# A change to a kernel

A Trainium2 kernel in raw Bass. Each change is traced through the code before it is run; then its result is given, and at the end why.

## The inputs

From the reference program:

~~~python
kernel_name = 'mk_early_fusion_d2_tok_img1024_r4_3a2726'
~~~

The reference program's inputs, by name, type and shape:

~~~text
x: float32 [16, 3, 128, 128]
txt: float32 [16, 77, 256]
L0_tok_W: float32 [256, 768]
L0_tok_b: float32 [256]
L0_attn_Wq: float32 [256, 256]
L0_attn_bq: float32 [256]
L0_attn_Wk: float32 [256, 256]
L0_attn_bk: float32 [256]
L0_attn_Wv: float32 [256, 256]
L0_attn_bv: float32 [256]
L0_attn_Wo: float32 [256, 256]
L0_attn_bo: float32 [256]
L0_ffn_gate_w: float32 [16, 256]
L0_ffn_e_bias: float32 [16]
L0_ffn_gate_proj: float32 [16, 128, 256]
L0_ffn_up_proj: float32 [16, 128, 256]
L0_ffn_down_proj: float32 [16, 256, 128]
L0_ffn_shared_gate_w: float32 [128, 256]
L0_ffn_shared_up_w: float32 [128, 256]
L0_ffn_shared_down_w: float32 [256, 128]
L1_attn_Wv: float32 [256, 256]
L1_attn_bv: float32 [256]
L1_attn_Wo: float32 [256, 256]
L1_attn_bo: float32 [256]
L1_ffn_w_gate: float32 [1024, 256]
L1_ffn_w_up: float32 [1024, 256]
L1_ffn_w_down: float32 [256, 1024]
~~~

## The kernel

This version passes the check below. Parts that the changes do not touch are left out, as marked.

~~~python
from contextlib import ExitStack
import numpy as np
import concourse.bass as bass
from concourse import mybir
ALU = mybir.AluOpType
ACT = mybir.ActivationFunctionType
AX = mybir.AxisListType
F32 = mybir.dt.float32
BF16 = mybir.dt.bfloat16
F16 = mybir.dt.float16
U32 = mybir.dt.uint32
P = 128
D = 256
KT = D // P
IMAGES = 16
PATCHES = 64
TEXT = 77
SEQ = PATCHES + TEXT
ROWS = IMAGES * SEQ
TILES = -(-ROWS // P)
PADDED = TILES * P
EMB_K = 768 // P
EMB_TILES = IMAGES * PATCHES // P
PAIR = 2
PASSES = TILES // PAIR
HEADS = 16
DH = D // HEADS
HH = HEADS // KT
REM = SEQ - P
HR = HH * REM
VC = 3 * DH + 1
# ... lines 32 to 34 left out
EXPERTS = 16
BRANCHES = EXPERTS + 1
INTER = 128
GROUPS = 4
TOPK = 4
CHUNK = 3 * P
CHUNKS = PADDED // CHUNK
# ... lines 42 to 45 left out
LN_EPS = 1e-5
LOWEST = -3.0e38
def for_each(eng, count, body):
    body(0)
    with eng.Fori(1, count) as i:
        body(i)
def steps(eng, step, peeled, lag):
    for tau in range(PAIR * peeled):
        step(tau, tau % PAIR)
    if peeled < PASSES:
        with eng.Fori(peeled, PASSES) as i:
            for u in range(PAIR):
                step(PAIR * i + u, u)
    for tau in range(TILES, TILES + lag):
        step(tau, tau % PAIR)
def exists(t):
    return not isinstance(t, int) or 0 <= t < TILES
def reuses(t, slots=PAIR):
    return not isinstance(t, int) or t >= slots
def is_first(i):
    return isinstance(i, int) and i == 0
class Chain:
    def __init__(self, eng, semaphore):
        self.eng, self.semaphore, self.base, self.n, self.per_pass = eng, semaphore, 0, 0, 0
# ... lines 70 to 74 left out
    def link(self, instruction):
        instruction.then_inc(self.semaphore, 1)
        self.n += 1
        self.eng.wait_ge(self.semaphore, self.base + self.n)
def fusion_kernel(nc, patches_t, txt, w_emb_t, b_emb, w_qkv, b_qkv, w_o0, b_o0, w_gate_t, e_bias,
# ... lines 80 to 82 left out
    with ctx:
        def sb(name, shape, dt=F32):
            return ctx.enter_context(nc.sbuf_tensor(name, shape, dt))
        def sem(name):
            return nc.alloc_semaphore(name=name)
# ... lines 88 to 90 left out
        v_dram = dram("v_dram", [PADDED, HEADS * VC], BF16)
        o_dram = dram("o_dram", [PADDED, D])
        h = sb("h", [P, TILES, D])
        qT = sb("qT", [P, KT, PADDED])
        kT = sb("kT", [P, KT, PADDED])
        stats = sb("stats", [P, TILES, 6])
        mean_var = sb("mean_var", [P, TILES, 2])
        rstd = sb("rstd", [P, TILES])
        shift = sb("shift", [P, TILES])
        expo = sb("expo", [P, TILES])
        ident = sb("ident", [P, P])
# ... lines 102 to 107 stand in the diff
        wgate_sb = sb("wgate_sb", [P, KT, EXPERTS])
        bqkv_sb = sb("bqkv_sb", [P, 3 * D])
# ... lines 110 to 112 left out
        ebias_sb = sb("ebias_sb", [P, EXPERTS])
        ffn_up_q = sb("ffn_up_q", [P, KT, 2 * INNER], BF16)
        ffn_down_q = sb("ffn_down_q", [P, IB, D], BF16)
        w_scale = sb("w_scale", [P, 3])
        cos_sb = sb("cos_sb", [P, TILES, 2 * DH])
        sin_sb = sb("sin_sb", [P, TILES, 2 * DH])
# ... lines 119 to 124 stand in the diff
        moe_up = BRANCHES * 2 * INTER
        region = sb("region", [P, 18600])
# ... lines 127 to 156 left out
        bank = [ctx.enter_context(nc.psum_tensor(f"bank{n}", [P, BANK], F32)) for n in range(8)]
        def col(t, n=1):
            return lambda x: x[:, bass.ds(t, 1), :].rearrange("p a c -> p (a c)")
        def tile_cols(x, t):
            return x[:, :, bass.ds(P * t, P)]
        def embed_phase():
# ... lines 163 to 182 left out
            with nc.Block() as block:
                @block.sync
                def _(sp):
# ... lines 186 to 192 left out
                    def body(i):
# ... lines 194 to 198 left out
                        for u in range(PAIR):
                            t = PAIR * i + u
                            sp.wait_ge(s_add, t + 1)
                            for j in range(2):
                                dst = h0_dram[bass.ds(SEQ * (2 * t + j), PATCHES), :]
                                sp.dma_start(dst, xn[PATCHES * j:PATCHES * (j + 1), u, :]).then_inc(s_st[u], 16)
                    for_each(sp, EMB_TILES // PAIR, body)
                    for u in range(PAIR):
                        sp.wait_ge(s_st[u], 16 * 2 * EMB_TILES // PAIR)
# ... lines 208 to 210 left out
                @block.gpsimd
                def _(pool):
# ... lines 213 to 219 stand in the diff
                    pool.dma_start(o_dram[ROWS:PADDED, :], zero[0:pad, :]).then_inc(s_pad, 16)
# ... lines 221 to 227 stand in the diff
                        act.dma_start(dst, src).then_inc(s_late, 16)
                    raw_up = ffn_raw[:, 0:KT * 2 * INNER].rearrange("p (k c) -> p k c", k=KT)
# ... lines 230 to 248 left out
                def _(pe):
                    pe.wait_ge(s_const, 16 * n_const)
                    def body(i):
                        for u in range(PAIR):
                            t = PAIR * i + u
                            pe.wait_ge(s_patch[u], 16 * i + 16)
                            if not is_first(i):
                                pe.wait_ge(s_add, t - 1)
                            for k in range(EMB_K):
                                mm = nc.tensor.matmul(bank[u][:, 0:D], patch[u][:, k, :], w_emb[:, k, :],
# ... lines 259 to 265 stand in the diff
                def _(dve):
                    dve.wait_ge(s_const, 16 * n_const)
                    def body(i):
                        for u in range(PAIR):
                            t = PAIR * i + u
                            dve.wait_ge(s_mm, t + 1)
                            if not is_first(i):
                                dve.wait_ge(s_st[u], 32 * i)
                            nc.vector.tensor_tensor(xn[:, u, :], bank[u][:, 0:D], bemb_sb[:, :], ALU.add).then_inc(s_add, 1)
# ... lines 275 to 290 left out
                    for g, (raw, q) in enumerate(parts):
                        chain.link(nc.vector.tensor_scalar(raw, raw, inverse[:, g:g + 1], ROUND, ALU.mult, ALU.add))
                        chain.link(nc.vector.tensor_scalar(raw, raw, ROUND, 1.0, ALU.subtract, ALU.min))
# ... lines 294 to 315 stand in the diff
            with nc.Block() as block:
                @block.vector
                def _(dve):
# ... lines 319 to 326 stand in the diff
                    raise_power(pool, 0, TILES, s_var, 1, s_rstd)
        def project_phase(layer):
            n = f"p{layer}_"
            s_xn, s_tx, s_xT = sem(n + "xn"), sem(n + "tx"), sem(n + "xT")
            s_qk, s_v = sem(n + "qk"), sem(n + "v")
            s_qkb, s_vb = sem(n + "qkb"), sem(n + "vb")
# ... lines 333 to 339 stand in the diff
            qk_rot = work[:, :, 4 * D:6 * D]
            v = work[:, :, 6 * D:7 * D]
            v_res = work[:, :, 7 * D:8 * D]
            w = wqkv_sb if layer == 0 else wv1_sb
            bias = bqkv_sb if layer == 0 else bv1_sb
# ... lines 345 to 351 stand in the diff
                return x.rearrange("p (h c) -> p h c", c=DH)
# ... lines 353 to 358 stand in the diff
                            if layer == 0:
                                pool.wait_ge(s_qkb, t + 1)
# ... lines 361 to 365 left out
                                c = c.unsqueeze(2).broadcast_to([P, 2, HEADS, DH])
                                nc.gpsimd.tensor_tensor(o, x, c, ALU.mult).then_inc(s_cos, 1)
# ... lines 368 to 380 stand in the diff
                    def step(tau, u):
                        t = tau
                        if exists(t):
                            if reuses(t):
                                act.wait_ge(s_tx, t - 1)
                            nc.scalar.activation(xn[:, u, :], col(t)(h), ACT.Identity, bias=shift[:, bass.ds(t, 1)],
                                                 scale=rstd[:, bass.ds(t, 1)]).then_inc(s_xn, 1)
                        t = tau - 1
                        if exists(t):
                            act.wait_ge(s_tx, t + 1)
                            if reuses(t):
                                act.wait_ge(s_v, t - 1)
                            nc.scalar.activation(xT[:, 1 - u, :], bank[1 - u][:, 0:D], ACT.Copy).then_inc(s_xT, 1)
# ... lines 394 to 406 stand in the diff
                                nc.scalar.activation(tile_cols(qT, t), src[:, 0:KT], ACT.Copy)
                                nc.scalar.activation(tile_cols(kT, t), src[:, KT:2 * KT], ACT.Copy).then_inc(s_qT, 1)
                            else:
                                nc.scalar.activation(tile_cols(qT, t), src, ACT.Copy, scale=0.5).then_inc(s_qT, 1)
                    steps(act, step, PEELED, TURN)
                @block.tensor
                def _(pe):
                    def step(tau, u):
# ... lines 415 to 448 left out
                def _(dve):
                    def step(tau, u):
                        t = tau - ROTATE
                        if exists(t) and layer == 0:
# ... lines 453 to 458 left out
                            for a in range(2):
                                for w2 in range(2):
                                    sw = s[:, a, :, w2].unsqueeze(1).broadcast_to([P, HEADS, DH // 2])
                                    last = nc.vector.tensor_tensor(o[:, a, :, :, w2], x[:, a, :, :, 1 - w2], sw, ALU.mult)
# ... lines 463 to 467 left out
                        if exists(t):
                            if layer == 0:
# ... lines 470 to 472 left out
                                nc.vector.tensor_tensor(qk[:, u, :], bank[4 + u][:, :], bias[:, 0:2 * D], ALU.add).then_inc(s_qkb, 1)
# ... lines 474 to 477 left out
                                    dve.wait_ge(s_tq, t - 1)
                            nc.vector.tensor_tensor(v[:, u, :], bank[2 + u][:, 0:D], bias[:, qk_cols:qk_cols + D], ALU.add).then_inc(s_vb, 1)
# ... lines 480 to 493 stand in the diff
            s_zero = sem(n + "zero")
# ... lines 495 to 507 left out
            s_chain, s_pchain = sem(n + "chain"), sem(n + "pchain")
            s_st = [sem(n + f"st{u}") for u in range(PAIR)]
# ... lines 510 to 538 left out
                    def body(i, last=False):
                        for u in range(PAIR):
                            b = PAIR * i + u
                            sp.wait_ge(s_r, b + 1)
                            if not last:
                                load(b + PAIR, u)
                            store(b, u)
# ... lines 546 to 591 left out
                    def body(i, last=False):
                        for u in range(PAIR):
                            last_keys(PAIR * i + u, u, is_first(i))
                            if not last:
                                masks(PAIR * i + PAIR + u, u, False)
                        for u in range(PAIR):
                            b = PAIR * i + u
                            last_rows(b, u, is_first(i), 2 * b)
# ... lines 600 to 809 left out
        def output_phase(layer):
            n = f"o{layer}_"
            slots = 2 * PAIR
# ... lines 813 to 819 stand in the diff
                @block.sync
                def _(sp):
                    def load(t, slot):
                        sp.dma_start(o_in[:, slot, :], o_dram[bass.ds(P * t, P), :]).then_inc(s_ld[slot], 16)
                    for t in range(slots):
                        load(t, t)
                    if layer == 0:
                        sp.dma_start(gu_sb, w_gu_t.rearrange("(k p) e c -> p k e c", p=P)).then_inc(s_moe, 16)
                        sp.dma_start(down_sb, w_down_t).then_inc(s_moe, 16)
# ... lines 829 to 831 left out
                            load(slots * i + u, u)
# ... lines 833 to 840 stand in the diff
                        t = tau
                        if exists(t):
                            nc.gpsimd.tensor_tensor(col(t)(h), col(t)(h), bo_sb[layer][:, :], ALU.add).then_inc(s_bias, 1)
                        t = tau - LAG + 1
                        if exists(t):
                            raise_power(pool, t, 1, s_var, t + 1, s_rstd)
                    steps(pool, step, 3, LAG)
                @block.tensor
                def _(pe):
                    def turn(t, u, slot, loaded):
                        pe.wait_ge(s_ld[slot], loaded)
                        if reuses(t):
                            pe.wait_ge(s_T, t - 1)
                        for k in range(KT):
                            mm = nc.tensor.transpose(bank[u][:, P * k:P * (k + 1)], o_in[:, slot, P * k:P * (k + 1)], ident[:, :])
                        mm.then_inc(s_t, 1)
# ... lines 857 to 878 left out
                def _(act):
                    def body(i):
                        for u in range(PAIR):
                            t = PAIR * i + u
                            act.wait_ge(s_t, t + 1)
                            if not is_first(i):
                                act.wait_ge(s_mm, t - 1)
                            nc.scalar.activation(xT[:, u, :], bank[u][:, 0:D], ACT.Copy).then_inc(s_T, 1)
                    for_each(act, PASSES, body)
                @block.vector
                def _(dve):
                    def step(tau, u):
                        t = tau
                        if exists(t):
# ... lines 893 to 1020 stand in the diff
                        tt(a2, four[:, :, 0:2], four[:, :, 2:4], ALU.max)
                        chain.link(tt(b2, four[:, :, 0:2], four[:, :, 2:4], ALU.min))
                        tt(top1, a2[:, :, 0], a2[:, :, 1], ALU.max)
                        tt(mid, a2[:, :, 0], a2[:, :, 1], ALU.min)
# ... lines 1025 to 1073 stand in the diff
            s_silu, s_prod, s_in, s_dn, s_y = (sem("m_" + x) for x in ("silu", "prod", "in", "dn", "y"))
            s_st, s_mv, s_var, s_rstd, s_shift = (sem("m_" + x) for x in ("stats", "mv", "var", "rstd", "shift"))
# ... lines 1076 to 1079 left out
            with nc.Block() as block:
                @block.gpsimd
                def _(pool):
                    sel0 = select[:, :, :]
                    pool.memset(sel0, 0.0).then_inc(s_sel, 1)
                    for a in range(3):
                        pool.wait_ge(s_sel, a + 1)
                        pool.affine_select(out=sel0, in_=sel0, compare_op=ALU.not_equal, fill=1.0, base=-EXPERTS * a,
                                           pattern=[[-1, EXPERTS], [0, P]], channel_multiplier=1).then_inc(s_sel, 1)
                    def powers(c):
                        raise_power(pool, 3 * c, 3, s_var, c + 1, s_rstd)
                    for_each(pool, CHUNKS, powers)
# ... lines 1092 to 1097 stand in the diff
                            e, n = order[s], BRANCHES * c + s
                            if e < EXPERTS:
# ... lines 1100 to 1127 left out
                def _(act):
                    def body(c):
                        for s in range(BRANCHES):
                            n = BRANCHES * c + s
                            act.wait_ge(s_g, n + 1)
                            if not (is_first(c) and s < 2):
                                act.wait_ge(s_prod, n - 1)
                            nc.scalar.activation(silu[:, s % 2, :], bank[s % 2][:, 0:CHUNK], ACT.Silu).then_inc(s_silu, 1)
                    for_each(act, CHUNKS, body)
                @block.vector
                def _(dve):
                    def body(c):
                        for s in range(BRANCHES):
# ... lines 1141 to 1155 left out
                            nc.vector.tensor_tensor(inter[:, s % 2, :], prod[:, s % 2, :], bank[4][:, 0:CHUNK], ALU.mult).then_inc(s_in, 1)
                        dve.wait_ge(s_dn, BRANCHES * c + BRANCHES)
                        for j in range(3):
                            t = 3 * c + j
                            nc.vector.tensor_tensor(col(t)(h), bank[5 + j][:, 0:D], col(t)(h), ALU.add).then_inc(s_y, 1)
# ... lines 1161 to 1172 stand in the diff
            s = {x: sem("f_" + x) for x in names}
            s_chain, s_sc, s_round = (sem("f_" + x) for x in ("chain", "sc", "round"))
            s_st = [sem(f"f_st{u}") for u in range(PAIR)]
            at = [0]
            def cut(n):
                at[0] += n
                return region[:, at[0] - n:at[0]]
            x_all = cut(TILES * D).rearrange("p (t c) -> p t c", c=D)
            q1 = cut(TILES * D // 2).bitcast(BF16).rearrange("p (t c) -> p t c", c=D)
            q1T = cut(TILES * D // 2).bitcast(BF16).rearrange("p (t c) -> p t c", c=D)
# ... lines 1183 to 1189 stand in the diff
            q2 = work[:, 0, INNER:2 * INNER].bitcast(BF16).rearrange("p (u c) -> p u c", u=PAIR)
            prod = work[:, 1, :].rearrange("p (u c) -> p u c", u=PAIR)
            BATCH = TILES // 3
            batches = TILES // BATCH
            LAG = 3
            PEELED = 3
            with nc.Block() as block:
                @block.gpsimd
                def _(pool):
                    pool.memset(round_c, ROUND).then_inc(s_round, 1)
                @block.sync
                def _(sp):
                    def body(i):
                        for u in range(PAIR):
                            t = PAIR * i + u
                            sp.wait_ge(s["out"], t + 1)
                            sp.dma_start(out[bass.ds(P * t, P), :], res[:, u, :]).then_inc(s_st[u], 16)
# ... lines 1207 to 1216 left out
                def _(act):
# ... lines 1218 to 1223 left out
                    def batch(c):
                        act.wait_ge(s_sc, c + 1)
                        for j in range(BATCH):
                            t = BATCH * c + j
                            nc.scalar.activation(col(t)(x_all), col(t)(x_all), ACT.Identity, bias=round_c,
                                                 scale=inv1[:, bass.ds(t, 1)]).then_inc(s["r1"], 1)
# ... lines 1230 to 1233 left out
                    def step(tau, u):
                        if exists(tau):
                            for b in range(2):
                                act.wait_ge(s[f"g{b}"], tau + 1)
# ... lines 1238 to 1244 stand in the diff
                            x = prod[:, 1 - u, :]
                            nc.scalar.activation(x, x, ACT.Identity, bias=round_c, scale=inv2[:, bass.ds(t, 1)]).then_inc(s["r2"], 1)
                        t = tau - 2
                        if exists(t):
# ... lines 1249 to 1251 left out
                            src = bank[5][:, :].bitcast(BF16).rearrange("p (k r) -> p k r", r=P)
# ... lines 1253 to 1255 left out
                def _(pe):
                    def turn(c):
# ... lines 1258 to 1299 left out
                def _(dve):
                    chain = Chain(dve, s_chain)
                    V = nc.vector
                    base = chain.n
                    links = [0]
                    def scales(c):
                        chain.n, chain.base = 0, base + c * links[0]
                        for j in range(BATCH):
                            t = BATCH * c + j
                            V.tensor_scalar(col(t)(x_all), col(t)(h), rstd[:, bass.ds(t, 1)], shift[:, bass.ds(t, 1)],
                                            ALU.mult, ALU.add).then_inc(s["xn"], 1)
                        dve.wait_ge(s["xn"], BATCH * c + BATCH)
                        a, d, inv = (x[:, bass.ds(BATCH * c, BATCH)] for x in (amax, step1, inv1))
                        chain.link(V.tensor_reduce(a, x_all[:, bass.ds(BATCH * c, BATCH), :], AX.X, ALU.max, apply_absolute_value=True))
                        chain.link(V.tensor_scalar(a, a, 1e-5, None, ALU.max))
                        V.tensor_scalar(d, a, 1.0 / 127.0, None, ALU.mult)
# ... lines 1316 to 1321 stand in the diff
                        for j in range(BATCH):
                            t = BATCH * c + j
                            dve.wait_ge(s["r1"], t + 1)
                            V.tensor_scalar(col(t)(q1), col(t)(x_all), ROUND, 127.0, ALU.subtract, ALU.min).then_inc(s["q1"], 1)
# ... lines 1326 to 1336 left out
                    def step(tau, u):
# ... lines 1338 to 1386 left out
    iota = np.tile(np.arange(EXPERTS, dtype=np.float32), (P, 1))
# ... lines 1388 to 1429 left out
~~~

## The check

Each version is built for the chip and then run in the instruction-level simulator with its race detector on. The run must end, and the outputs must be finite and agree with the reference within bounds. A version can fail by a data race, a semaphore race, a deadlock, NaN or inf, wrong values, a read of memory that it has not written, or a refusal by the build. The simulator fills memory that was never written with NaN and refuses most reads of bytes that still belong to an earlier tile.

## Change 1, to the kernel above

~~~diff
--- before.py
+++ after.py
@@ -102,6 +102,7 @@
         ident_bf = sb("ident_bf", [P, P], BF16)
         iota = sb("iota", [P, EXPERTS])
         ones = sb("ones", [P, P])
+        carrier = sb("carrier", [P, 1])
         wqkv_sb = sb("wqkv_sb", [P, KT, 3 * D])
         wo_sb = [sb(f"wo{n}_sb", [P, KT, D]) for n in range(2)]
         wv1_sb = sb("wv1_sb", [P, KT, D])
@@ -119,6 +120,7 @@
         mask_sb = sb("mask_sb", [P, HH])
         rmask_sb = sb("rmask_sb", [HR, HH])
         rmask_bf = sb("rmask_bf", [HR, HH], BF16)
+        s_moe = nc.alloc_semaphore(name="moe")
         xn = sb("xn", [P, PAIR, D])
         xT = sb("xT", [P, PAIR, D])
         work = sb("work", [P, PAIR, 2 * INNER])
@@ -213,7 +215,6 @@
                     pool.memset(zero, 0.0).then_inc(s_zero, 1)
                     pool.memset(ones[:, :], 1.0).then_inc(s_ones, 1)
                     pool.memset(expo[:, :], -0.5).then_inc(s_ones, 1)
-                    pool.memset(v_out[:, :, :], 1.0).then_inc(s_ones, 1)
                     pool.wait_ge(s_zero, 1)
                     pad = PADDED - ROWS
                     pool.dma_start(h0_dram[ROWS:PADDED, :], zero[0:pad, :]).then_inc(s_pad, 16)
@@ -221,7 +222,7 @@
                     rows = h0_dram[0:ROWS, :].rearrange("(b s) c -> b s c", s=SEQ)
                     pool.dma_start(rows[:, PATCHES:SEQ, :], txt).then_inc(s_pad, 16)
                     pool.wait_ge(s_pad, 16 * 3)
-                    pool.wait_ge(s_ones, 3)
+                    pool.wait_ge(s_ones, 2)
                 @block.scalar
                 def _(act):
                     def up(dst, src):
@@ -259,7 +260,7 @@
                                                       start=(k == 0), stop=(k == EMB_K - 1))
                             mm.then_inc(s_mm, 1)
                     for_each(pe, EMB_TILES // PAIR, body)
-                    pe.wait_ge(s_ones, 3)
+                    pe.wait_ge(s_ones, 2)
                     pe.wait_ge(s_sum, 1)
                     nc.tensor.matmul(bank[2][:, 0:3], ones[:, :], abs_sum, start=True, stop=True).then_inc(s_tot, 1)
                 @block.vector
@@ -294,22 +295,25 @@
                         chain.link(nc.vector.tensor_scalar(q, raw, -1.0, None, ALU.max))
         xT_patch = qT[:, :, 0:PAIR * EMB_K * P // KT].rearrange("p k (a r) -> p k a r", r=P)
         v_zero = kT[:, 0, 0:D]
-        v_out = sb("v_out", [P, PAIR, HEADS * VC], BF16)
-        def means(dve, t, n, ready, count, done):
+        v_all = region[:, 0:TILES * HEADS * VC // 2].bitcast(BF16).rearrange("p (t c) -> p t c", t=TILES)
+        def carry():
+            nc.vector.tensor_copy(carrier[:, :], ones[:, 0:1])
+        def means(dve, slot, n, ready, count, done):
             dve.wait_ge(ready, count)
-            for j in range(n):
-                last = nc.vector.bn_aggr(col(t + j)(mean_var), col(t + j)(stats))
+            carry()
+            for j in range(slot, slot + n):
+                last = nc.vector.bn_aggr(mean_var[:, j, :], stats[:, j, :])
             last.then_inc(done, 1)
-        def variances(dve, t, n, ready, count, done):
+        def variances(dve, t, slot, n, ready, count, done):
             dve.wait_ge(ready, count)
-            nc.vector.tensor_scalar(rstd[:, bass.ds(t, n)], mean_var[:, bass.ds(t, n), 1], LN_EPS, None, ALU.add).then_inc(done, 1)
+            nc.vector.tensor_scalar(rstd[:, bass.ds(t, n)], mean_var[:, slot:slot + n, 1], LN_EPS, None, ALU.add).then_inc(done, 1)
         def raise_power(pool, t, n, ready, count, done):
             pool.wait_ge(ready, count)
             r = rstd[:, bass.ds(t, n)]
             nc.gpsimd.tensor_tensor(r, r, expo[:, 0:n], ALU.pow).then_inc(done, 1)
-        def shifts(dve, t, n, ready, count, done):
+        def shifts(dve, t, slot, n, ready, count, done):
             dve.wait_ge(ready, count)
-            nc.vector.scalar_tensor_tensor(shift[:, bass.ds(t, n)], mean_var[:, bass.ds(t, n), 0], -1.0, rstd[:, bass.ds(t, n)],
+            nc.vector.scalar_tensor_tensor(shift[:, bass.ds(t, n)], mean_var[:, slot:slot + n, 0], -1.0, rstd[:, bass.ds(t, n)],
                                            ALU.mult, ALU.mult).then_inc(done, 1)
         def stats_phase():
             s_st, s_mv, s_var, s_rstd, s_shift = (sem("st_" + x) for x in ("stats", "mv", "var", "rstd", "shift"))
@@ -319,8 +323,8 @@
                     for t in range(TILES):
                         nc.vector.bn_stats(stats[:, t, :], h[:, t, :]).then_inc(s_st, 1)
                     means(dve, 0, TILES, s_st, TILES, s_mv)
-                    variances(dve, 0, TILES, s_mv, 1, s_var)
-                    shifts(dve, 0, TILES, s_rstd, 1, s_shift)
+                    variances(dve, 0, 0, TILES, s_mv, 1, s_var)
+                    shifts(dve, 0, 0, TILES, s_rstd, 1, s_shift)
                     dve.wait_ge(s_shift, 1)
                 @block.gpsimd
                 def _(pool):
@@ -333,7 +337,7 @@
             s_cos, s_sin, s_rot = sem(n + "cos"), sem(n + "sin"), sem(n + "rot")
             s_tq, s_qT = sem(n + "tq"), sem(n + "qT")
             s_v0, s_r1, s_v1, s_v2 = sem(n + "v0"), sem(n + "r1"), sem(n + "v1"), sem(n + "v2")
-            s_st = [sem(n + f"st{u}") for u in range(PAIR)]
+            s_one, s_st = sem(n + "one"), sem(n + "st")
             qk_cols = 2 * D if layer == 0 else 0
             qk = work[:, :, 0:2 * D]
             qk_cos = work[:, :, 2 * D:4 * D]
@@ -345,7 +349,8 @@
             turned = qk_rot if layer == 0 else v
             turns = 4 if layer == 0 else 2
             s_turned = s_rot if layer == 0 else s_vb
-            v_parts = [v_out[:, u, :].rearrange("p (h c) -> p h c", c=VC) for u in range(PAIR)]
+            def v_parts(t):
+                return col(t)(v_all).rearrange("p (h c) -> p h c", c=VC)
             PRODUCT, ROTATE, TURN = 2, 3, 4
             PEELED = 3
             def heads(x):
@@ -353,6 +358,8 @@
             with nc.Block() as block:
                 @block.gpsimd
                 def _(pool):
+                    columns = v_all.rearrange("p t (h c) -> p (t h) c", c=VC)
+                    pool.memset(columns[:, :, VC - 1:VC], 1.0).then_inc(s_one, 1)
                     def step(tau, u):
                         t = tau - ROTATE
                         if exists(t):
@@ -368,13 +375,13 @@
                             pool.wait_ge(s_v0, t + 1)
                             if reuses(t):
                                 pool.wait_ge(s_v2, t - 1)
-                            nc.gpsimd.tensor_tensor(heads(v_res[:, 1 - u, :]), heads(v[:, 1 - u, :]), v_parts[1 - u][:, :, 0:DH],
+                            nc.gpsimd.tensor_tensor(heads(v_res[:, 1 - u, :]), heads(v[:, 1 - u, :]), v_parts(t)[:, :, 0:DH],
                                                     ALU.subtract).then_inc(s_r1, 1)
                         t = tau - TURN
                         if exists(t):
                             pool.wait_ge(s_v1, t + 1)
-                            nc.gpsimd.tensor_tensor(v_parts[u][:, :, 2 * DH:3 * DH], heads(v_res[:, u, :]),
-                                                    v_parts[u][:, :, DH:2 * DH], ALU.subtract).then_inc(s_v2, 1)
+                            nc.gpsimd.tensor_tensor(v_parts(t)[:, :, 2 * DH:3 * DH], heads(v_res[:, u, :]),
+                                                    v_parts(t)[:, :, DH:2 * DH], ALU.subtract).then_inc(s_v2, 1)
                     steps(pool, step, PEELED, TURN)
                 @block.scalar
                 def _(act):
@@ -394,13 +401,11 @@
                         t = tau - ROTATE
                         if exists(t):
                             act.wait_ge(s_vb, t + 1)
-                            if reuses(t):
-                                act.wait_ge(s_st[1 - u], (16 // PAIR) * (t - (1 - u)))
-                            nc.scalar.activation(v_parts[1 - u][:, :, 0:DH], heads(v[:, 1 - u, :]), ACT.Copy).then_inc(s_v0, 1)
+                            nc.scalar.activation(v_parts(t)[:, :, 0:DH], heads(v[:, 1 - u, :]), ACT.Copy).then_inc(s_v0, 1)
                         t = tau - TURN
                         if exists(t):
                             act.wait_ge(s_r1, t + 1)
-                            nc.scalar.activation(v_parts[u][:, :, DH:2 * DH], heads(v_res[:, u, :]), ACT.Copy).then_inc(s_v1, 1)
+                            nc.scalar.activation(v_parts(t)[:, :, DH:2 * DH], heads(v_res[:, u, :]), ACT.Copy).then_inc(s_v1, 1)
                             act.wait_ge(s_tq, t + 1)
                             src = bank[6 + u][:, 0:turns * P].rearrange("p (k q) -> p k q", q=P)
                             if layer == 0:
@@ -480,14 +485,13 @@
                     steps(dve, step, PEELED, TURN)
                 @block.sync
                 def _(sp):
+                    sp.wait_ge(s_one, 1)
                     def body(i):
-                        for u in range(PAIR):
-                            t = PAIR * i + u
-                            sp.wait_ge(s_v2, t + 1)
-                            sp.dma_start(v_dram[bass.ds(P * t, P), :], v_out[:, u, :]).then_inc(s_st[u], 16)
+                        sp.wait_ge(s_v2, PAIR * i + PAIR)
+                        dst = v_dram[bass.ds(PAIR * P * i, PAIR * P), :].rearrange("(u p) c -> p u c", p=P)
+                        sp.dma_start(dst, v_all[:, bass.ds(PAIR * i, PAIR), :]).then_inc(s_st, 16)
                     for_each(sp, PASSES, body)
-                    for u in range(PAIR):
-                        sp.wait_ge(s_st[u], 16 * PASSES)
+                    sp.wait_ge(s_st, 16 * PASSES)
         def attention_phase(layer):
             n = f"a{layer}_"
             keys = kT if layer == 0 else qT
@@ -813,7 +817,6 @@
             s_ld = [sem(n + f"ld{u}") for u in range(slots)]
             s_t, s_T, s_mm, s_bias, s_add = (sem(n + x) for x in ("t", "T", "mm", "bias", "add"))
             s_st, s_mv, s_var, s_rstd, s_shift = (sem(n + x) for x in ("stats", "mv", "var", "rstd", "shift"))
-            s_moe = sem(n + "moe")
             o_in = work[:, 0, 0:slots * D].rearrange("p (u c) -> p u c", u=slots)
             LAG = 4
             with nc.Block() as block:
@@ -833,8 +836,6 @@
                     for t in range(TILES // slots * slots, TILES):
                         sp.wait_ge(s_t, t - slots + 1)
                         load(t, t % slots)
-                    if layer == 0:
-                        sp.wait_ge(s_moe, 32)
                 @block.gpsimd
                 def _(pool):
                     def step(tau, u):
@@ -893,128 +894,135 @@
                             dve.wait_ge(s_mm, t + 1)
                             dve.wait_ge(s_bias, t + 1)
                             nc.vector.tensor_tensor(col(t)(h), bank[2 + u][:, 0:D], col(t)(h), ALU.add).then_inc(s_add, 1)
+                        t = tau - 4
+                        if exists(t):
+                            shifts(dve, t, u, 1, s_rstd, t + 1, s_shift)
+                        t = tau - 3
+                        if exists(t):
+                            variances(dve, t, 1 - u, 1, s_mv, t + 1, s_var)
+                        t = tau - 2
+                        if exists(t):
+                            means(dve, u, 1, s_st, t + 1, s_mv)
                         t = tau - 1
                         if exists(t):
                             dve.wait_ge(s_add, t + 1)
-                            nc.vector.bn_stats(col(t)(stats), col(t)(h)).then_inc(s_st, 1)
-                        t = tau - 2
-                        if exists(t):
-                            means(dve, t, 1, s_st, t + 1, s_mv)
-                        t = tau - 3
-                        if exists(t):
-                            variances(dve, t, 1, s_mv, t + 1, s_var)
-                        t = tau - 4
-                        if exists(t):
-                            shifts(dve, t, 1, s_rstd, t + 1, s_shift)
+                            carry()
+                            nc.vector.bn_stats(stats[:, 1 - u, :], col(t)(h)).then_inc(s_st, 1)
                     steps(dve, step, 3, LAG)
                     dve.wait_ge(s_shift, TILES)
         w_rows = sb("w_rows", [P, PADDED], BF16)
-        w3 = sb("w3", [P, PAIR, P], BF16)
-        group_pad = sb("group_pad", [P, PAIR, 8])
         def route_phase():
             s_chain = sem("r_chain")
+            s_zero = sem("r_zero")
             s_xn, s_tx, s_xT, s_res = sem("r_xn"), sem("r_tx"), sem("r_xT"), sem("r_res")
             s_mm, s_sig, s_w, s_tw, s_wT = (sem("r_" + x) for x in ("mm", "sig", "w", "tw", "wT"))
-            sc = work[:, 0, 0:2048]
-            at = [0]
+            at = [KT * moe_up + BRANCHES * D]
             def cut(n):
-                a = at[0]
                 at[0] += n
-                return sc[:, a:a + n]
-            scores = cut(PAIR * EXPERTS)
-            choice = cut(PAIR * EXPERTS)
-            hi2 = cut(PAIR * GROUPS * 2)
-            lo2 = cut(PAIR * GROUPS * 2)
-            top1, mid, low = cut(PAIR * GROUPS), cut(PAIR * GROUPS), cut(PAIR * GROUPS)
-            gval = cut(PAIR * 8).rearrange("p (t k) -> p t k", t=PAIR)
-            gidx = cut(PAIR * 8).bitcast(U32).rearrange("p (t k) -> p t k", t=PAIR)
-            ghot = cut(PAIR * GROUPS * 2).rearrange("p (t g k) -> p t g k", t=PAIR, k=2)
-            gmask = cut(PAIR * GROUPS)
-            kept = cut(PAIR * EXPERTS)
-            kval = cut(PAIR * 8).rearrange("p (t k) -> p t k", t=PAIR)
-            kidx = cut(PAIR * 8).bitcast(U32).rearrange("p (t k) -> p t k", t=PAIR)
-            khot = cut(PAIR * EXPERTS * TOPK).rearrange("p (t e k) -> p t e k", t=PAIR, k=TOPK)
-            chosen = cut(PAIR * EXPERTS)
-            weight = cut(PAIR * EXPERTS)
-            den = cut(PAIR)
-            rest = cut(PAIR * EXPERTS)
-            carrier = cut(1)
-            w_part = w3[:, :, 0:3 * EXPERTS].rearrange("p t (a e) -> p t a e", a=3)
+                return region[:, at[0] - n:at[0]]
+            BATCH = TILES // 3
+            batches = TILES // BATCH
+            PEELED, LAG = 2, 2
+            scores_all = cut(TILES * EXPERTS)
+            w3 = cut(TILES * P // 2).bitcast(BF16).rearrange("p (t c) -> p t c", t=TILES)
+            choice = cut(BATCH * EXPERTS)
+            hi2 = cut(BATCH * GROUPS * 2)
+            lo2 = cut(BATCH * GROUPS * 2)
+            top1, mid, low = cut(BATCH * GROUPS), cut(BATCH * GROUPS), cut(BATCH * GROUPS)
+            group_pad = cut(BATCH * 8).rearrange("p (t k) -> p t k", t=BATCH)
+            gval = cut(BATCH * 8).rearrange("p (t k) -> p t k", t=BATCH)
+            gidx = cut(BATCH * 8).bitcast(U32).rearrange("p (t k) -> p t k", t=BATCH)
+            ghot = cut(BATCH * GROUPS * 2).rearrange("p (t g k) -> p t g k", t=BATCH, k=2)
+            gmask = cut(BATCH * GROUPS)
+            kept = cut(BATCH * EXPERTS)
+            kval = cut(BATCH * 8).rearrange("p (t k) -> p t k", t=BATCH)
+            kidx = cut(BATCH * 8).bitcast(U32).rearrange("p (t k) -> p t k", t=BATCH)
+            khot = cut(BATCH * EXPERTS * TOPK).rearrange("p (t e k) -> p t e k", t=BATCH, k=TOPK)
+            chosen = cut(BATCH * EXPERTS)
+            weight = cut(BATCH * EXPERTS)
+            den = cut(BATCH)
+            rest = cut(BATCH * EXPERTS)
+            assert at[0] <= 18600
             def by_tile(x):
-                return x.rearrange("p (t e) -> p t e", t=PAIR)
+                return x.rearrange("p (t e) -> p t e", t=BATCH)
             with nc.Block() as block:
+                @block.gpsimd
+                def _(pool):
+                    pool.memset(w3[:, :, :], 0.0).then_inc(s_zero, 1)
+                    pool.memset(group_pad[:, :, :], LOWEST).then_inc(s_zero, 1)
                 @block.scalar
                 def _(act):
-                    def body(i):
-                        for u in range(PAIR):
-                            t = PAIR * i + u
-                            if not is_first(i):
+                    def step(tau, u):
+                        t = tau
+                        if exists(t):
+                            if reuses(t):
                                 act.wait_ge(s_tx, t - 1)
                             nc.scalar.activation(xn[:, u, :], col(t)(h), ACT.Identity, bias=shift[:, bass.ds(t, 1)],
                                                  scale=rstd[:, bass.ds(t, 1)]).then_inc(s_xn, 1)
-                        for u in range(PAIR):
-                            t = PAIR * i + u
+                        t = tau - 1
+                        if exists(t):
                             act.wait_ge(s_tx, t + 1)
-                            if not is_first(i):
+                            if reuses(t):
                                 act.wait_ge(s_mm, t - 1)
-                            nc.scalar.activation(xT[:, u, :], bank[u][:, 0:D], ACT.Copy).then_inc(s_xT, 1)
-                            nc.scalar.activation(tile_cols(qT, t), bank[u][:, 0:D].rearrange("p (k q) -> p k q", q=P),
+                            nc.scalar.activation(xT[:, 1 - u, :], bank[1 - u][:, 0:D], ACT.Copy).then_inc(s_xT, 1)
+                            nc.scalar.activation(tile_cols(qT, t), bank[1 - u][:, 0:D].rearrange("p (k q) -> p k q", q=P),
                                                  ACT.Copy).then_inc(s_res, 1)
-                        for u in range(PAIR):
-                            t = PAIR * i + u
+                        t = tau - 2
+                        if exists(t):
                             act.wait_ge(s_mm, t + 1)
-                            if not is_first(i):
-                                act.wait_ge(s_w, i)
-                            nc.scalar.activation(scores[:, EXPERTS * u:EXPERTS * (u + 1)], bank[2 + u][:, 0:EXPERTS],
+                            nc.scalar.activation(scores_all[:, bass.ds(EXPERTS * t, EXPERTS)], bank[2 + u][:, 0:EXPERTS],
                                                  ACT.Sigmoid).then_inc(s_sig, 1)
-                        for u in range(PAIR):
-                            t = PAIR * i + u
+                    steps(act, step, PEELED, LAG)
+                    def copy_out(c):
+                        for j in range(BATCH):
+                            t = BATCH * c + j
                             act.wait_ge(s_tw, t + 1)
-                            src = bank[4 + u][:, :].bitcast(BF16)[:, 0:P]
+                            src = bank[4 + j % 2][:, :].bitcast(BF16)[:, 0:P]
                             nc.scalar.activation(w_rows[:, bass.ds(P * t, P)], src, ACT.Copy).then_inc(s_wT, 1)
-                    for_each(act, PASSES, body)
+                    for_each(act, batches, copy_out)
                 @block.tensor
                 def _(pe):
-                    def body(i):
-                        for u in range(PAIR):
-                            t = PAIR * i + u
+                    def step(tau, u):
+                        t = tau
+                        if exists(t):
                             pe.wait_ge(s_xn, t + 1)
-                            if not is_first(i):
+                            if reuses(t):
                                 pe.wait_ge(s_res, t - 1)
                             for k in range(KT):
                                 mm = nc.tensor.transpose(bank[u][:, P * k:P * (k + 1)], xn[:, u, P * k:P * (k + 1)], ident[:, :])
                             mm.then_inc(s_tx, 1)
-                        for u in range(PAIR):
-                            t = PAIR * i + u
+                        t = tau - 1
+                        if exists(t):
                             pe.wait_ge(s_xT, t + 1)
-                            if not is_first(i):
+                            if reuses(t):
                                 pe.wait_ge(s_sig, t - 1)
                             for k in range(KT):
-                                mm = nc.tensor.matmul(bank[2 + u][:, 0:EXPERTS], xT[:, u, P * k:P * (k + 1)], wgate_sb[:, k, :],
+                                mm = nc.tensor.matmul(bank[3 - u][:, 0:EXPERTS], xT[:, 1 - u, P * k:P * (k + 1)], wgate_sb[:, k, :],
                                                       start=(k == 0), stop=(k == KT - 1))
                             mm.then_inc(s_mm, 1)
-                        for u in range(PAIR):
-                            t = PAIR * i + u
-                            pe.wait_ge(s_w, i + 1)
-                            if not is_first(i):
+                    steps(pe, step, PEELED, LAG)
+                    def turn(c):
+                        for j in range(BATCH):
+                            t = BATCH * c + j
+                            pe.wait_ge(s_w, c + 1)
+                            if not (is_first(c) and j < 2):
                                 pe.wait_ge(s_wT, t - 1)
-                            nc.tensor.transpose(bank[4 + u][:, :].bitcast(BF16)[:, 0:P],
-                                                w3[:, u, :], ident_bf[:, :]).then_inc(s_tw, 1)
-                    for_each(pe, PASSES, body)
+                            nc.tensor.transpose(bank[4 + j % 2][:, :].bitcast(BF16)[:, 0:P],
+                                                w3[:, bass.ds(t, 1), :].rearrange("p a c -> p (a c)"), ident_bf[:, :]).then_inc(s_tw, 1)
+                    for_each(pe, batches, turn)
                 @block.vector
                 def _(dve):
                     chain = Chain(dve, s_chain)
-                    nc.vector.memset(w3[:, :, :], 0.0)
-                    chain.link(nc.vector.memset(group_pad[:, :, :], LOWEST))
-                    base = chain.n
+                    dve.wait_ge(s_zero, 2)
                     links = [0]
-                    def body(i):
-                        chain.n = 0
-                        chain.base = base + i * links[0]
+                    def body(c):
+                        chain.n, chain.base = 0, c * links[0]
                         V = nc.vector
                         tt = V.tensor_tensor
-                        dve.wait_ge(s_sig, PAIR * i + PAIR)
-                        eb = ebias_sb[:, :].unsqueeze(1).broadcast_to([P, PAIR, EXPERTS])
+                        scores = scores_all[:, bass.ds(BATCH * EXPERTS * c, BATCH * EXPERTS)]
+                        w_part = w3[:, bass.ds(BATCH * c, BATCH), 0:3 * EXPERTS].rearrange("p t (a e) -> p t a e", a=3)
+                        dve.wait_ge(s_sig, BATCH * c + BATCH)
+                        eb = ebias_sb[:, :].unsqueeze(1).broadcast_to([P, BATCH, EXPERTS])
                         chain.link(tt(by_tile(choice), by_tile(scores), eb, ALU.add))
                         four = choice.rearrange("p (g x) -> p g x", x=4)
                         a2, b2 = (x.rearrange("p (g x) -> p g x", x=2) for x in (hi2, lo2))
@@ -1025,49 +1033,45 @@
                         chain.link(tt(low, b2[:, :, 0], b2[:, :, 1], ALU.max))
                         chain.link(tt(mid, mid, low, ALU.max))
                         g4 = group_pad[:, :, 0:GROUPS]
-                        chain.link(tt(g4, top1.rearrange("p (t g) -> p t g", t=PAIR), mid.rearrange("p (t g) -> p t g", t=PAIR), ALU.add))
-                        V.tensor_copy(carrier, ones[:, 0:1])
-                        for u in range(PAIR):
+                        chain.link(tt(g4, top1.rearrange("p (t g) -> p t g", t=BATCH), mid.rearrange("p (t g) -> p t g", t=BATCH), ALU.add))
+                        carry()
+                        for u in range(BATCH):
                             last = V.max(gval[:, u, :], group_pad[:, u, :])
                         chain.link(last)
-                        V.tensor_copy(carrier, ones[:, 0:1])
-                        for u in range(PAIR):
+                        carry()
+                        for u in range(BATCH):
                             last = V.max_index(gidx[:, u, :], gval[:, u, :], group_pad[:, u, :])
                         chain.link(last)
-                        io = iota[:, 0:GROUPS].unsqueeze(1).unsqueeze(3).broadcast_to([P, PAIR, GROUPS, 2])
-                        ix = gidx[:, :, 0:2].unsqueeze(2).broadcast_to([P, PAIR, GROUPS, 2])
+                        io = iota[:, 0:GROUPS].unsqueeze(1).unsqueeze(3).broadcast_to([P, BATCH, GROUPS, 2])
+                        ix = gidx[:, :, 0:2].unsqueeze(2).broadcast_to([P, BATCH, GROUPS, 2])
                         chain.link(tt(ghot, io, ix, ALU.is_equal))
                         chain.link(V.tensor_reduce(gmask, ghot.rearrange("p t g k -> p (t g) k"), AX.X, ALU.add))
-                        gm = gmask.unsqueeze(2).broadcast_to([P, PAIR * GROUPS, 4])
+                        gm = gmask.unsqueeze(2).broadcast_to([P, BATCH * GROUPS, 4])
                         chain.link(tt(kept.rearrange("p (g x) -> p g x", x=4), four, gm, ALU.mult))
-                        V.tensor_copy(carrier, ones[:, 0:1])
-                        for u in range(PAIR):
+                        carry()
+                        for u in range(BATCH):
                             last = V.max(kval[:, u, :], kept[:, EXPERTS * u:EXPERTS * (u + 1)])
                         chain.link(last)
-                        V.tensor_copy(carrier, ones[:, 0:1])
-                        for u in range(PAIR):
+                        carry()
+                        for u in range(BATCH):
                             last = V.max_index(kidx[:, u, :], kval[:, u, :], kept[:, EXPERTS * u:EXPERTS * (u + 1)])
                         chain.link(last)
-                        io = iota[:, :].unsqueeze(2).broadcast_to([P, EXPERTS, TOPK])
-                        for u in range(PAIR):
-                            ix = kidx[:, u, 0:TOPK].unsqueeze(1).broadcast_to([P, EXPERTS, TOPK])
-                            last = tt(khot[:, u], io, ix, ALU.is_equal)
-                        chain.link(last)
+                        io = iota[:, :].unsqueeze(1).unsqueeze(3).broadcast_to([P, BATCH, EXPERTS, TOPK])
+                        ix = kidx[:, :, 0:TOPK].unsqueeze(2).broadcast_to([P, BATCH, EXPERTS, TOPK])
+                        chain.link(tt(khot, io, ix, ALU.is_equal))
                         chain.link(V.tensor_reduce(chosen, khot.rearrange("p t e k -> p (t e) k"), AX.X, ALU.add))
                         chain.link(tt(weight, scores, chosen, ALU.mult))
                         chain.link(V.tensor_reduce(den, by_tile(weight), AX.X, ALU.add))
                         chain.link(V.tensor_scalar(den, den, 1e-20, None, ALU.add))
                         chain.link(V.reciprocal(den, den))
                         chain.link(V.tensor_scalar(den, den, 2.5, None, ALU.mult))
-                        chain.link(tt(by_tile(weight), by_tile(weight), den.unsqueeze(2).broadcast_to([P, PAIR, EXPERTS]), ALU.mult))
-                        if not is_first(i):
-                            dve.wait_ge(s_tw, PAIR * i)
+                        chain.link(tt(by_tile(weight), by_tile(weight), den.unsqueeze(2).broadcast_to([P, BATCH, EXPERTS]), ALU.mult))
                         chain.link(V.tensor_copy(w_part[:, :, 0, :], by_tile(weight)))
                         chain.link(tt(by_tile(rest), by_tile(weight), w_part[:, :, 0, :], ALU.subtract))
                         chain.link(V.tensor_copy(w_part[:, :, 1, :], by_tile(rest)))
                         tt(w_part[:, :, 2, :], by_tile(rest), w_part[:, :, 1, :], ALU.subtract).then_inc(s_w, 1)
                         links[0] = links[0] or chain.n
-                    for_each(dve, PASSES, body)
+                    for_each(dve, batches, body)
         select = sb("select", [P, EXPERTS, P], BF16)
         def expert_phase():
             s_sel, s_g, s_u, s_wb = sem("m_sel"), sem("m_g"), sem("m_u"), sem("m_wb")
@@ -1092,6 +1096,7 @@
                 @block.tensor
                 def _(pe):
                     pe.wait_ge(s_sel, 4)
+                    pe.wait_ge(s_moe, 32)
                     def body(c):
                         x = [qT[:, k, bass.ds(CHUNK * c, CHUNK)] for k in range(KT)]
                         def up(s):
@@ -1161,12 +1166,13 @@
                         for j in range(3):
                             t = 3 * c + j
                             dve.wait_ge(s_y, t + 1)
-                            nc.vector.bn_stats(col(t)(stats), col(t)(h)).then_inc(s_st, 1)
-                        means(dve, 3 * c, 3, s_st, 3 * c + 3, s_mv)
-                        variances(dve, 3 * c, 3, s_mv, c + 1, s_var)
+                            carry()
+                            nc.vector.bn_stats(stats[:, j, :], col(t)(h)).then_inc(s_st, 1)
+                        means(dve, 0, 3, s_st, 3 * c + 3, s_mv)
+                        variances(dve, 3 * c, 0, 3, s_mv, c + 1, s_var)
+                        shifts(dve, 3 * c, 0, 3, s_rstd, c + 1, s_shift)
                     for_each(dve, CHUNKS, body)
-                    shifts(dve, 0, TILES, s_rstd, CHUNKS, s_shift)
-                    dve.wait_ge(s_shift, 1)
+                    dve.wait_ge(s_shift, CHUNKS)
         def ffn_phase():
             names = ("xn", "r1", "q1", "t1", "q1T", "g0", "u0", "sl0", "p0", "g1", "u1", "sl1", "p1", "sc2", "r2", "q2", "t2",
                      "q2T", "dn", "out")
@@ -1183,7 +1189,7 @@
             q2T = cut(PAIR * INNER // 2).bitcast(BF16).rearrange("p (u k r) -> p u k r", u=PAIR, r=P)
             res = cut(PAIR * D).rearrange("p (u c) -> p u c", u=PAIR)
             amax, step1, inv1 = cut(TILES), cut(TILES), cut(TILES)
-            sc1 = cut(TILES * 2).rearrange("p (t g) -> p t g", g=2)
+            sc1 = cut(TILES * 3).rearrange("p (t g) -> p t g", g=3)
             amax2, inv2, sc2 = cut(TILES), cut(TILES), cut(TILES)
             round_c = cut(1)
             silu = work[:, 0, 0:INNER].rearrange("p (b c) -> p b c", b=2)
@@ -1238,7 +1244,7 @@
                                 if reuses(tau, 1):
                                     act.wait_ge(s[f"p{b}"], tau)
                                 nc.scalar.activation(silu[:, b, :], bank[2 * b][:, :], ACT.Silu,
-                                                     scale=sc1[:, bass.ds(tau, 1), 0]).then_inc(s[f"sl{b}"], 1)
+                                                     scale=sc1[:, bass.ds(tau, 1), 2 * b]).then_inc(s[f"sl{b}"], 1)
                         t = tau - 1
                         if exists(t):
                             act.wait_ge(s["sc2"], t + 1)
@@ -1316,6 +1322,7 @@
                         chain.link(V.reciprocal(inv, a))
                         V.tensor_scalar(sc1[:, bass.ds(BATCH * c, BATCH), 0], d, w_scale[:, 0:1], None, ALU.mult)
                         V.tensor_scalar(sc1[:, bass.ds(BATCH * c, BATCH), 1], d, w_scale[:, 1:2], None, ALU.mult)
+                        V.tensor_scalar(sc1[:, bass.ds(BATCH * c, BATCH), 2], d, w_scale[:, 0:1], None, ALU.mult)
                         V.tensor_scalar(inv, inv, 127.0, None, ALU.mult).then_inc(s_sc, 1)
                         links[0] = links[0] or chain.n
                     def quantised(c):
~~~

### Trace

1. The diff, in order.
- `carrier` [P,1] and one global `s_moe`.
- The embed memset of `v_out` goes; `s_ones` targets drop from 3 to 2.
- `v_out` becomes `v_all`, a bf16 view of `region`. `means`, `variances` and `shifts` take slots, and `carry` is added.
- `stats_phase` calls pass slot 0.
- Project: `s_one`, a single `s_st`, `v_parts(t)`, a Pool memset of the ones columns, no ACT wait on `s_st`, one DMA per pair.
- Output: the `s_moe` wait goes; the DVE sub-steps run oldest first on stats slots.
- Route: batches of 6, scratch in `region`, skewed ACT and PE steps, a Pool block for zeroing.
- Expert: PE waits `s_moe` 32; `stats` has slots 0..2; `shifts` runs per chunk.
- FFN: `sc1` gains column 2.

2. Embed counts. Two memsets remain on `s_ones` (`ones`, `expo`), and both waiters ask for 2. The count closes.

3. `v_all` shape. ROWS = 16*141 = 2256, TILES = 18, HEADS*VC = 16*49 = 784. The view takes 18*784/2 = 7056 fp32 columns of 18600, giving 14112 bf16 = 18*784. Destination rows 256i + 128u + p match `"(u p) c -> p u c"`, and the source is [P,2,784].

4. Who writes `v_all` before the DMA? Columns 0:16 and 16:32 per head come from ACT, 32:48 from Pool, 48 from the memset. SP waits `s_one` 1 once, then `s_v2` 2i+2: 2 at i=0, 10 at i=4, 18 at i=8. Pool's v2 write waits `s_v1`, which ACT issues after v0 of the same tile, so all four columns are ordered. Each tile has its own bytes, so the removed ACT wait guarded a reuse that no longer exists. ACT's v0 may overlap the memset in time, but bytes 0:16 and column 48 are disjoint.

5. DMA semaphore. Nine DMAs share `s_st`, with one wait at 16*9 = 144, the full total. The Trainium skill's DMA page warns that intermediate counts on a shared semaphore tell nothing about one DMA; no intermediate value is used here.

6. Could `v_all` overwrite live `region` data? MoE weights load in `output_phase(0)`, while project 1 writes columns 0:7056. The call order is left out. The expert phase ends by making `rstd` and `shift` for every tile, which project 1 needs, and route needs those of output 0. That places the experts between output 0 and project 1, so the weights are consumed by then. The definitions of `gu_sb` and `down_sb` are left out too; the route base `KT * moe_up + BRANCHES * D` = 8704 + 4352 = 13056 fits them.

7. The moved MoE wait. DMAs add 16 each; PE waits 32 before its loops. During route the DMAs may still write below 13056. Route scratch adds 288 + 1152 + 1350 = 2790, ending at 15846, under 18600 and disjoint from the weights.

8. Output slots. Tile t: `bn_stats` at tau=t+1, slot 1-u = t%2; `means` at t+2, slot u = t%2; `variances` at t+3, slot 1-u = t%2; `shifts` at t+4, slot u = t%2. Stats slot reuse: `bn_stats` of t+2 falls at tau=t+3, after `variances` waited `s_mv` t+1, so the aggregate has finished reading. Mean slot reuse: at tau=t+4 `shifts(t)` reads and `means(t+2)` writes later in the same step. For t=0 that is step 4, for t=10 step 14, for t=15 step 19. For t=16 nothing reuses the slot.

9. Is that write-after-read, with no wait, a race? Both are VectorE instructions. The skill says the queue is strict FIFO, and its VectorE page says the next op does not start until the pipe empties; its stated danger is read-after-write. `variances` and `carry` stand between as well when both exist, and the write trails the read. The repeated `carrier` writes are write-after-write on that queue, and nothing reads `carrier`. How strictly the detector treats this pair cannot be settled from the code. Some doubt remains.

10. Output progress. At step tau DVE `shifts` waits `s_rstd` tau-3, which Pool raises at its step tau-1 after `variances(tau-4)`, issued by DVE at tau-1. No cycle. The tail tau=18..21 finishes `shifts` for 14..17, and the final wait is 18.

11. Route ACT and PE. tau=0: xn(0), then tx(0). tau=1: xn(1), xT(0); PE runs tx(1), mm(0) into bank[2]. tau=2: xn(2) needs `s_tx` 1, xT(1), then scores(0) needs `s_mm` 1. PE tx(2) needs `s_res` 1, mm(1) uses bank[3]. In the middle, tau=10: xn(10) needs `s_tx` 9, scores(8) reads bank[2], and mm(9) into bank[3] needs `s_sig` 8. At tau=19 scores(17) reads bank[3]. Each bank is freed by `s_res` or `s_sig` of tile t-2, which protects the bank collision rule; no cycle appears.

12. Route batches. DVE waits `s_sig` 6, 12, 18. `w3` is zeroed by Pool before `s_zero`=2 (with `group_pad`), DVE waits 2, and PE waits `s_w` c+1. Tiles 0 and 1 skip the `s_wT` wait; tile 2 waits 1, tile 6 waits 5, tile 17 waits 16. Since 6 is even, `j % 2` equals t%2 and banks 4 and 5 alternate correctly. `w3` is per tile, so the removed `s_tw` wait guards nothing. `links[0]` is set by trip 0 and scales trips 1 and 2.

13. Route operands. `khot` is [P,6,16,4] with inputs stepping (0,1,0) and (8,0,1), three free dims, the form `ghot` also takes. `four` is [P,24,4], `top1` 24 wide, `gm` [P,24,4]. The widths agree.

14. Expert. Chunk c: three `bn_stats`, `means` at `s_st` 3c+3, `variances` at `s_mv` c+1, Pool power at `s_var` c+1, `shifts` at `s_rstd` c+1; the last wait is 6. Next-chunk `means` waits on `s_st` raised after `shifts(c)`, so the slots are safe.

15. FFN. Column 2*b is 0 or 2, both holding d times `w_scale` column 0, written before `s_sc`. Gate scaling keeps its value. The added 18 columns are small.

16. Weighing. No certain fault emerged. The riskiest new access is `means(t+2)` overwriting the `mean_var` slot read by `shifts(t)`, closed by placing `shifts` first on the in-order DVE queue. Left-out region views and detector strictness leave a data race as the main alternative. The forecast is a pass.

Verdict before the run: it passes the check (chance of passing: 79 in 100).

### Result

The version failed with a data race.

~~~text
RaceCondition: Single-core race (core 0)
WRITE(carrier) without proper synchronization with prior op WRITE(carrier) which is DVE instruction #529, but this WRITE is only synchronized with DVE instructions through #527.
Prior Instruction I-3432 : DVE TensorCopy wait:S[o0_stats]>=1 out=[dt.float32@carrier_set:[[1, 128], [1, 1]]] in=[dt.float32@ones_set:[[128, 128], [1, 1]]] 
Current Instruction I-3435 : DVE TensorCopy wait:S[o0_add]>=2 out=[dt.float32@carrier_set:[[1, 128], [1, 1]]] in=[dt.float32@ones_set:[[128, 128], [1, 1]]] 
~~~

## Why change 1 failed

Another version passed the same check. Against the failing version:

~~~diff
--- before.py
+++ after.py
@@ -102,7 +102,7 @@
         ident_bf = sb("ident_bf", [P, P], BF16)
         iota = sb("iota", [P, EXPERTS])
         ones = sb("ones", [P, P])
-        carrier = sb("carrier", [P, 1])
+        carrier = sb("carrier", [P, 4])
         wqkv_sb = sb("wqkv_sb", [P, KT, 3 * D])
         wo_sb = [sb(f"wo{n}_sb", [P, KT, D]) for n in range(2)]
         wv1_sb = sb("wv1_sb", [P, KT, D])
@@ -296,11 +296,11 @@
         xT_patch = qT[:, :, 0:PAIR * EMB_K * P // KT].rearrange("p k (a r) -> p k a r", r=P)
         v_zero = kT[:, 0, 0:D]
         v_all = region[:, 0:TILES * HEADS * VC // 2].bitcast(BF16).rearrange("p (t c) -> p t c", t=TILES)
-        def carry():
-            nc.vector.tensor_copy(carrier[:, :], ones[:, 0:1])
+        def carry(k=0):
+            nc.vector.tensor_copy(carrier[:, k:k + 1], ones[:, 0:1])
         def means(dve, slot, n, ready, count, done):
             dve.wait_ge(ready, count)
-            carry()
+            carry(3)
             for j in range(slot, slot + n):
                 last = nc.vector.bn_aggr(mean_var[:, j, :], stats[:, j, :])
             last.then_inc(done, 1)
@@ -902,6 +902,8 @@
                             variances(dve, t, 1 - u, 1, s_mv, t + 1, s_var)
                         t = tau - 2
                         if exists(t):
+                            if reuses(t):
+                                dve.wait_ge(s_shift, t - 1)
                             means(dve, u, 1, s_st, t + 1, s_mv)
                         t = tau - 1
                         if exists(t):
@@ -1166,8 +1168,10 @@
                         for j in range(3):
                             t = 3 * c + j
                             dve.wait_ge(s_y, t + 1)
-                            carry()
+                            carry(j)
                             nc.vector.bn_stats(stats[:, j, :], col(t)(h)).then_inc(s_st, 1)
+                        if not is_first(c):
+                            dve.wait_ge(s_shift, c)
                         means(dve, 0, 3, s_st, 3 * c + 3, s_mv)
                         variances(dve, 3 * c, 0, 3, s_mv, c + 1, s_var)
                         shifts(dve, 3 * c, 0, 3, s_rstd, c + 1, s_shift)
~~~

The rule comes from the message: a second `WRITE(carrier)` must be synchronized with the earlier one, even though both are DVE instructions.

At tau=2 in `output_phase`, `means` for tile 0 waits `s_st` 1 and runs `carry()`. This is I-3432, DVE #529. `bn_aggr` follows. In the same step the `bn_stats` branch for tile 1 runs `dve.wait_ge(s_add, t + 1)`, value 2, then `carry()` again: I-3435. `s_add` 2 was raised by the add issued at tau=1, before #529. The newest instruction proved complete is #527, likely the tile 0 `bn_stats` that `s_st` 1 covers. Both copies write the single column of `carrier`, and no wait between them covers #529, so the pair is a race.

The repair widens `carrier` to [P, 4] and uses `carry(3)` in `means`, while `bn_stats` keeps `carry()` on column 0. In `output_phase`, column 0 is rewritten only after a `means` wait on `s_st`, and column 3 only after a `variances` wait on `s_mv`. In the expert loop, `carry(j)` separates three copies that had only `s_y` waits between them. That site was also exposed (not run).

For `carrier` only the checker objects: both copies write the same 1.0 from `ones`, and no printed line reads `carrier`. The split takes away the overlap, but no wrong data was at stake.

The trace in hindsight. Step 9 went wrong. It named the pair, "The repeated `carrier` writes are write-after-write on that queue", and excused it by queue order and by the absence of readers. The kernel's own `Chain.link` waits on the same engine after an instruction, and the old route code had `chain.link(last)` between its `carrier` copies. Asking which wait covers the copy in `means` before the next `carry()` would have shown that `s_add` 2 predates it.

Step 9 also quoted the pipe-empties sentence of the Trainium skill's VectorE page without its qualification that an op which is not held starts earlier.

The same step left `mean_var` in doubt, and step 16 then called that access "closed by placing `shifts` first on the in-order DVE queue", which is again queue order in place of a wait. At tau=4 `shifts` reads slot 0 for tile 0, then `means` for tile 2 writes it after `s_st` 3, raised by an instruction issued at tau=3. Nothing covers the read (not run). The passing version adds `dve.wait_ge(s_shift, t - 1)`. Step 14 holds under the message's "through" rule, since the next chunk's `bn_stats` are issued after `shifts`; the added `s_shift` wait there only repeats that order.

To carry over. When a helper that writes one fixed scratch cell gains call sites on VectorE, find for each consecutive pair an explicit drain, or a wait on an increment from the earlier write or from a later compute instruction of that engine. For two VectorE writes this checker accepts neither queue order nor a cell without readers in its place.
